# A change to a kernel

A Trainium2 kernel in raw Bass. Each change is traced through the code before it is run; then its result is given, and at the end why.

## The inputs

From the reference program:

~~~python
kernel_name = 'mk_decoder_postln_d4_seqx_r8_480f0d'
~~~

The reference program's inputs, by name, type and shape:

~~~text
x: float32 [8, 256, 256]
ctx_2048: float32 [8, 64, 256]
mask_BxS2_bk0: bool [8, 64]
L0_attn_W_qkv: float32 [768, 256]
L0_attn_b_qkv: float32 [768]
L0_attn_W_out: float32 [256, 256]
L0_attn_b_out: float32 [256]
L0_xattn_Wq: float32 [256, 256]
L0_xattn_bq: float32 [256]
L0_xattn_Wkv: float32 [256, 512]
L0_xattn_bkv: float32 [512]
L0_xattn_Wp: float32 [256, 256]
L0_xattn_bp: float32 [256]
L0_ffn_w1: float32 [704, 256]
L0_ffn_w2: float32 [704, 256]
L0_ffn_w3: float32 [256, 704]
L1_attn_w_qkv: float32 [5120, 256]
L1_attn_w_o: float32 [256, 2048]
L1_attn_q_norm_w: float32 [128]
L1_attn_q_norm_b: float32 [128]
L1_attn_k_norm_w: float32 [128]
L1_attn_k_norm_b: float32 [128]
L1_xattn_wq: float32 [256, 256]
L1_xattn_bq: float32 [256]
L1_xattn_wkv: float32 [512, 256]
L1_xattn_bkv: float32 [512]
L1_xattn_wp: float32 [256, 256]
L1_xattn_bp: float32 [256]
L1_ffn_w1: float32 [1024, 256]
L1_ffn_g1: float32 [256]
L1_ffn_w2: float32 [1024, 256]
L1_ffn_g2: float32 [256]
L1_ffn_w3: float32 [256, 1024]
L1_ffn_g3: float32 [1024]
L2_attn_Wq: float32 [256, 256]
L2_attn_Wk: float32 [256, 256]
L2_attn_Wv: float32 [256, 256]
L2_attn_Wo: float32 [256, 256]
L2_attn_rms_w: float32 [256]
L2_xattn_Wq: float32 [256, 256]
L2_xattn_Wg: float32 [256, 256]
L2_xattn_bg: float32 [256]
L2_xattn_Wkv: float32 [512, 256]
L2_xattn_Wo: float32 [256, 256]
L2_ffn_gate_w: float32 [1024, 256]
L2_ffn_gate_b: float32 [1024]
L2_ffn_val_w: float32 [1024, 256]
L2_ffn_val_b: float32 [1024]
L2_ffn_out_w: float32 [256, 1024]
L2_ffn_out_b: float32 [256]
L3_attn_Wq: float32 [256, 4096]
L3_attn_Wk: float32 [256, 512]
L3_attn_Wv: float32 [256, 512]
L3_attn_Wo: float32 [4096, 256]
L3_attn_q_norm_w: float32 [128]
L3_attn_k_norm_w: float32 [128]
L3_ffn_w_gate: float32 [1024, 256]
L3_ffn_w_up: float32 [1024, 256]
L3_ffn_w_down: float32 [256, 1024]
~~~

## The kernel

This version passes the check below. Parts that the changes do not touch are left out, as marked.

~~~python
from contextlib import ExitStack
import numpy as np
import concourse.bass as bass
from concourse import mybir
P = 128
SEQS = 8
TOK = 256
TT = TOK // P
DM = 256
KC = DM // P
CTX = 64
HEADS = 16
DH = DM // HEADS
PAD = 32
PCH = HEADS * PAD // P
# ... lines 16 to 28 left out
AX = mybir.AxisListType
BLOBS = [
# ... lines 31 to 54 left out
class Views(dict):
    def __init__(self, tile, entries):
        at = 0
# ... lines 58 to 66 left out
class Counted:
    def __init__(self, eng, own):
        self.eng, self.own, self.count = eng, own, {}
    def __call__(self, ins, sem=None, free=False):
        sem = self.own if sem is None else sem
        ins.then_inc(sem, 1)
        self.count[id(sem)] = self.count.get(id(sem), 0) + 1
        if not free:
            self.eng.wait_ge(sem, self.count[id(sem)])
class Core:
    def __init__(self, nc, ctx):
# ... lines 78 to 81 left out
        self.X = self.sb("X", [P, (SEQS + 2) * TT, DM])
        self.const = self.sb("const", [P, width(CONSTS)])
        self.k = Views(self.const, CONSTS)
        self.idb = self.sb("idb", [P, P], BF16)
# ... lines 86 to 96 left out
        self.oT = self.sb("oT", [P, KC, TOK])
# ... lines 98 to 101 left out
        self.ps = ctx.enter_context(nc.psum_tensor("ps", [P, 8, 512], F32))
        self.loaded = [ctx.enter_context(nc.semaphore(f"loaded_{name}")) for name, _ in BLOBS]
    def sb(self, name, shape, dt=F32):
        return self.ctx.enter_context(self.nc.sbuf_tensor("s_" + name, shape, dt))
    def bank(self, n, dt=F32):
        b = self.ps[:, n, :]
        return b if dt is F32 else b.bitcast(dt)
class Sublayer:
    def __init__(self, core, n):
# ... lines 111 to 116 left out
        (self.x_copied, self.xT_made, self.xT_ready, self.y_made, self.var_ready, self.rstd_ready,
         self.vec_step, self.on_ready, self.oT_made, self.oT_ready, self.y_read) = self.sem(
# ... lines 119 to 124 left out
    def sb(self, name, shape, dt=F32):
        return self.ctx.enter_context(self.nc.sbuf_tensor(f"{self.tag}_{name}", shape, dt))
    def sem(self, *names):
        new = [self.ctx.enter_context(self.nc.semaphore(f"{self.tag}_{name}")) for name in names]
        self.sems += new
        return new
# ... lines 131 to 139 left out
    def pe_turn_x(self, pe, bank=0, t=0):
# ... lines 141 to 147 left out
    def act_xT(self, a, bank=0, t=0):
        c = self.core
        a.wait_ge(self.xT_made, t + 1)
        a.copy(c.XT[:], c.bank(bank).rearrange("p (k t) -> p k t", k=KC)).then_inc(self.xT_ready, 1)
# ... lines 152 to 162 left out
    def pe_project_on(self, pe, w, bank=1, t=0, tiles=range(TT)):
# ... lines 164 to 170 left out
    def act_oT(self, a, turn_bank=2, t=0):
        c = self.core
        a.wait_ge(self.oT_made, t + 1)
        a.copy(c.oT[:], c.bank(turn_bank).rearrange("p (k t) -> p k t", k=KC)).then_inc(self.oT_ready, 1)
    def vec_norm(self, v, i, bank, bias=None, apart=False):
# ... lines 176 to 198 left out
    def vec_norm_scale(self, v, at, t=0):
# ... lines 200 to 205 left out
    def vec_add_y(self, v, at, bank, bias, t=0):
# ... lines 207 to 248 left out
        last = pe.matmul(out, lhs(k), rhs(k), start=(k == 0), stop=(k == n - 1))
    return last
def causal_scores(pe, c, bank, q, k, K=slice(0, P)):
# ... lines 252 to 255 left out
        last = pe.matmul(out[:, j * P:(j + 1) * P], c.idb[:], c.causal[:], start=False, stop=True)
# ... lines 257 to 261 left out
def sublayer_l0_attn(core, n, prefetch):
    nc, c = core.nc, core
    PAIRS = HEADS // 2
    U = SEQS * PAIRS
# ... lines 266 to 281 left out
    with Sublayer(core, n) as S:
        w = S.w
        qT = S.sb("qT", [P, 2, 2, KC, TOK])
        kT = S.sb("kT", [P, 2, KC, TOK])
# ... lines 286 to 289 left out
        nmx = S.sb("negmax", [P, 4, TT, 2])
        ri = S.sb("rsums", [P, TT, HEADS])
        Xb = c.Xc
        (xb_ready, side_made, side_act, side_vec, scores_made, max_ready, exp_ready, turned, first_ready, second_ready,
         o_made, o_ready) = S.sem("xb_ready", "side_made", "side_act", "side_vec", "scores_made", "max_ready", "exp_ready",
# ... lines 295 to 300 left out
        def pe_side(pe, x):
            what, i = x
            m = number[x]
            if m:
                pe.wait_ge(side_act, act_through(steps[m - 1]))
                pe.wait_ge(side_vec, vec_through(steps[m - 1]))
# ... lines 307 to 310 left out
            elif what in ("Q", "K"):
                at = 0 if what == "Q" else KC
# ... lines 313 to 332 left out
            last.then_inc(side_made, 1)
        def act_side(a, x):
# ... lines 335 to 337 left out
            a.wait_ge(side_made, number[x] + 1)
# ... lines 339 to 345 left out
            last.then_inc(side_act, 1)
        def vec_side(v, x):
# ... lines 348 to 351 left out
            e.wait_ge(side_made, number[x] + 1)
# ... lines 353 to 370 left out
        with nc.Block() as block:
# ... lines 372 to 375 left out
            def _(pe):
                def scores(p):
                    i, m, ch, e = quad(p)
                    if p % PAIRS == 0:
                        pe.wait_ge(side_act, act_through(("K", i)))
                        pe.wait_ge(side_vec, vec_through(("Q", i)))
                    if p >= 2:
                        pe.wait_ge(exp_ready, p - 1)
# ... lines 384 to 392 left out
                    last.then_inc(scores_made, 1)
                def turn(p):
                    pe.wait_ge(exp_ready, p + 1)
                    if p:
                        pe.wait_ge(first_ready, p)
                        pe.wait_ge(second_ready, p)
                    for x in range(2):
                        last = turn_probs(pe, c.bank(4 + x), pr[:, p % 4, x, :], c.k["ident"])
                    last.then_inc(turned, 1)
                def values(q):
# ... lines 403 to 405 left out
                    if m == 0:
                        pe.wait_ge(side_vec, vec_through(("V", i)))
# ... lines 408 to 414 left out
                    last.then_inc(o_made, 1)
# ... lines 416 to 428 left out
            def _(a):
                def exps(p):
                    a.wait_ge(max_ready, p + 1)
                    if p >= 4:
                        a.wait_ge(turned, p - 3)
# ... lines 434 to 438 left out
                    last.then_inc(exp_ready, 1)
                def take_first(p):
                    a.wait_ge(turned, p + 1)
                    if p >= 4:
                        a.wait_ge(o_made, p // 2 - 1)
                    a.copy(prT[:, p // 2 % 2, 2 * (p % 2), :], c.bank(4)[:, 0:3 * P]).then_inc(first_ready, 1)
                def take_out(q):
                    a.wait_ge(o_made, q + 1)
                    a.copy(OT[:, q // 4 % 2, q % 4, :], c.bank(6)[:, 0:TOK]).then_inc(o_ready, 1)
# ... lines 448 to 460 left out
            def _(eng):
                v = Counted(eng, S.vec_step)
                def maxima(p):
                    eng.wait_ge(scores_made, p + 1)
                    s = c.ps[:, 2 * (p % 2):2 * (p % 2) + 2, :]
                    v(eng.tensor_reduce(nmx[:, p % 4, 0, :], s[:, :, 0:P], AX.X, ALU.max, negate=True), free=True)
                    v(eng.tensor_reduce(nmx[:, p % 4, 1, :], s[:, :, P:3 * P], AX.X, ALU.max, negate=True), max_ready, free=True)
                def take_second(p):
                    eng.wait_ge(turned, p + 1)
                    if p >= 4:
                        eng.wait_ge(o_made, p // 2 - 1)
# ... lines 472 to 474 left out
                for b in range(2):
                    for j in range(TT):
                        v(eng.memset(heads_of(V[:, b, j, :])[:, :, DH:DH + 1], 1.0), free=True)
                for x in steps[:4]:
                    vec_side(v, x)
                for s in SLOTS:
# ... lines 481 to 486 left out
                    i = s // PAIRS - 1
                    if s % PAIRS == 7 and i >= 0:
                        S.vec_norm_scale(v, i + 1, i)
            @block.gpsimd
            def _(g):
                g.wait_ge(S.loaded, 16)
                for i in range(SEQS):
                    if i:
                        g.wait_ge(side_vec, vec_through(("Y", i - 1)))
# ... lines 496 to 501 left out
def quantize_heads(v, x, am, sc, inv, tmp):
    e = v.eng
    v(e.tensor_reduce(am, heads_of(x), AX.X, ALU.max, apply_absolute_value=True))
    v(e.tensor_scalar(sc, am, 1.0 / 127.0, 1e-8, ALU.mult, ALU.max))
    v(e.reciprocal(inv, sc))
    v(e.tensor_tensor(heads_of(tmp), heads_of(x), spread(inv, DH), ALU.mult))
    v(e.tensor_scalar(tmp, tmp, MAGIC, MAGIC, ALU.add, ALU.subtract))
def sublayer_l0_cross(core, n, prefetch):
    nc, c = core.nc, core
    KEYS = SEQS * CTX
    KT = KEYS // P
    ROWS = 4 * DH
    QCH = HEADS * ROWS // P
    PAIRS = TT * HEADS // 2
# ... lines 516 to 522 stand in the diff
    for s in SLOTS:
        if s % PAIRS in STEP_AT:
            what, ahead = STEP_AT[s % PAIRS]
            i = s // PAIRS + ahead
            if 0 <= i < SEQS:
                step_at[s] = (what, i)
                steps.append((what, i))
    number = {x: m for m, x in enumerate(steps)}
    BY_ACT, BY_VEC = ("X", "T0", "T1", "oT"), ("Q", "Y")
    def act_through(x):
# ... lines 533 to 548 stand in the diff
        ks = S.sb("kscale", [P, 2, HEADS])
        rq = S.sb("rq", [P, TT, HEADS * ROWS], BF16)
        kT = S.sb("kT", [P, QCH, KEYS], BF16)
        qT = S.sb("qT", [P, 2, QCH, TOK], BF16)
        vT = S.sb("vT", [P, KC, KEYS])
        V = S.sb("V", [P, KT, DM], BF16)
# ... lines 555 to 571 stand in the diff
        K_TURN_BANK = (6, 0, 6, 1)
        def parts(j):
            return rq[:, j, :].rearrange("p (h r d) -> p r h d", h=HEADS, r=4)
        def turn_rows(pe, bank, j):
            for ch in range(QCH):
                last = pe.transpose(c.bank(bank, BF16)[:, ch * P:(ch + 1) * P], rq[:, j, ch * P:(ch + 1) * P], c.idb[:])
            return last
        def rows_of(bank):
            return c.bank(bank, BF16).rearrange("p (c t) -> p c t", c=QCH)
        def place(p):
            b, r = p // PAIRS, p % PAIRS
            return b, r // (PAIRS // TT), r % (PAIRS // TT)
        def pe_side(pe, x):
            what, i = x
            m = number[x]
            if m:
                pe.wait_ge(side_act, act_through(steps[m - 1]))
                pe.wait_ge(side_vec, vec_through(steps[m - 1]))
# ... lines 590 to 596 left out
            elif what in ("T0", "T1"):
                j = int(what[1])
                pe.wait_ge(q_parts, TT * i + j + 1)
                last = turn_rows(pe, 7, j)
            elif what == "oT":
# ... lines 602 to 605 left out
            else:
                for j in range(TT):
                    last = project(pe, halves[:, j, :], lambda k: c.oT[:, k, j * P:(j + 1) * P], lambda k: w["wp"][:, k, :])
            last.then_inc(side_made, 1)
        def act_side(a, x):
# ... lines 611 to 613 left out
            a.wait_ge(side_made, number[x] + 1)
            if what == "X":
                last = a.copy(c.XT[:], halves)
            elif what == "oT":
                last = a.copy(c.oT[:], halves)
            else:
                j = int(what[1])
                last = a.copy(qT[:, i % 2, :, j * P:(j + 1) * P], rows_of(7))
            last.then_inc(side_act, 1)
        def vec_side(v, x):
# ... lines 624 to 627 left out
            e.wait_ge(side_made, number[x] + 1)
            if what == "Q":
                if i:
                    e.wait_ge(q_parts, TT * i)
                v(e.tensor_tensor(row[:], halves, over(w["bq"], TT), ALU.add), side_vec)
                v(e.tensor_reduce(am[:], heads_of(flat(row[:]), 2 * HEADS), AX.X, ALU.max, apply_absolute_value=True))
                v(e.tensor_scalar(qs[:, i % 2, :], am[:], DH ** -0.5 / 127.0, 1e-8, ALU.mult, ALU.max))
                v(e.reciprocal(inv[:], qs[:, i % 2, :]))
                v(e.tensor_scalar(inv[:], inv[:], DH ** -0.5, None, ALU.mult), q_scaled)
            else:
                e.wait_ge(xb_ready, i + 1)
                v(e.tensor_tensor(c.R[:], Xb[:], halves, ALU.add), side_vec)
                S.vec_norm_stats(v)
        def pool_q(p, i):
            g = p.eng
            g.wait_ge(q_scaled, i + 1)
            if i:
                g.wait_ge(side_made, number["T1", i - 1] + 1)
            else:
                g.wait_ge(k_turned, KT)
            p(g.tensor_tensor(heads_of(flat(tmp[:]), 2 * HEADS), heads_of(flat(row[:]), 2 * HEADS), spread(inv[:], DH), ALU.mult))
            p(g.tensor_scalar(tmp[:], tmp[:], MAGIC, MAGIC, ALU.add, ALU.subtract))
            for j in range(TT):
                for part in range(3):
                    p(g.tensor_copy(parts(j)[:, part], heads_of(tmp[:, j, :])), q_parts if part == 2 else None, free=True)
        with nc.Block() as block:
# ... lines 654 to 659 stand in the diff
                    b, j, m = place(p)
                    if p == 0:
                        pe.wait_ge(kT_ready, KT)
# ... lines 663 to 698 stand in the diff
                for t in range(KT):
                    project(pe, c.bank(t)[:, 0:DM], lambda k: ctxT[:, k, t * P:(t + 1) * P],
                            lambda k: w["wk"][:, k, :]).then_inc(k_made, 1)
                for f in range(KC):
                    project(pe, c.bank(4 + f), lambda k: w["wv"][:, k, f * P:(f + 1) * P],
                            lambda k: ctxT[:, k, :]).then_inc(v_made, 1)
                for x in steps[:2]:
                    pe_side(pe, x)
                for t in range(KT):
# ... lines 708 to 712 left out
                pe.wait_ge(k_rows, KT)
                for t in range(KT):
                    for f in range(KC):
                        last = pe.transpose(c.bank(2 + t // 2)[:, (t % 2) * DM + f * P:(t % 2) * DM + (f + 1) * P],
                                            vT[:, f, t * P:(t + 1) * P], c.k["ident"])
                    if t % 2:
                        last.then_inc(v_turned, 1)
                for x in steps[2:4]:
                    pe_side(pe, x)
# ... lines 722 to 729 stand in the diff
                        values(s - VALUE_LAG)
            @block.scalar
            def _(a):
                def exps(p):
                    b, j, m = place(p)
                    a.wait_ge(max_ready, p + 1)
                    if p >= 3:
# ... lines 737 to 750 stand in the diff
                    a.activation(vT[:, f, :], c.bank(4 + f), ACT.Identity, bias=w["bv"][:, f:f + 1]).then_inc(vT_ready, 1)
                act_side(a, steps[0])
                for f in range(KC):
                    a.wait_ge(v_scaled, f + 1)
                    a.activation(vT[:, f, :], vT[:, f, :], ACT.Identity, bias=c.magic[:, 0:1], scale=vsc[:, f, 2:3]).then_inc(v_round, 1)
                for t in range(KT):
                    a.wait_ge(k_turned, t + 1)
                    a.copy(kT[:, :, t * P:(t + 1) * P], rows_of(K_TURN_BANK[t])).then_inc(kT_ready, 1)
                for x in steps[1:4]:
                    act_side(a, x)
# ... lines 761 to 768 stand in the diff
            def _(eng):
                v = Counted(eng, S.vec_step)
# ... lines 771 to 786 stand in the diff
                    if b:
                        eng.wait_ge(side_act, act_through(("oT", b - 1)))
                    v(eng.tensor_tensor(heads_of(flat(c.On[:]), 2 * HEADS), heads_of(c.bank(6), 2 * HEADS), spread(ri[:], DH), ALU.mult), o_read)
                    eng.sem_inc(S.on_ready, 1)
                eng.wait_ge(S.loaded, 16)
                for t in range(KT):
                    x = kx[:, t % 2, :]
                    eng.wait_ge(k_made, t + 1)
                    if t >= 2:
# ... lines 796 to 798 left out
                    v(eng.tensor_tensor(heads_of(x), heads_of(tmp[:, 0, :]), spread(ks[:, 0, :], DH), ALU.mult), k_rows)
                for f in range(KC):
                    eng.wait_ge(vT_ready, f + 1)
                    a_, s_, i_ = (vsc[:, f, x:x + 1] for x in range(3))
                    v(eng.tensor_reduce(a_, vT[:, f, :], AX.X, ALU.max, apply_absolute_value=True))
                    v(eng.tensor_scalar(s_, a_, 1.0 / 127.0, 1e-8, ALU.mult, ALU.max))
                    v(eng.reciprocal(i_, s_), v_scaled)
                vec_side(v, steps[1])
                for f in range(KC):
                    v(eng.tensor_scalar(w["wp"][:, f, :], w["wp"][:, f, :], vsc[:, f, 1:2], None, ALU.mult))
                for t in range(0, KT, 2):
                    eng.wait_ge(v_turned, t // 2 + 1)
                    v(eng.tensor_scalar(flat(V[:, t:t + 2, :]), c.bank(2 + t // 2), MAGIC, None, ALU.subtract), v_ready)
                    eng.sem_inc(v_ready, 1)
# ... lines 813 to 820 stand in the diff
                    if i >= 0 and s % PAIRS == VALUE_LAG - 1:
                        outputs(i)
                    if i >= 0 and s % PAIRS == 13:
                        S.vec_norm_scale(v, i + 1, i)
            @block.gpsimd
            def _(g):
                p = Counted(g, pool_step)
# ... lines 828 to 834 stand in the diff
                    x = kx[:, t % 2, :]
                    g.wait_ge(k_rows, t + 1)
                    if t >= 2:
                        g.wait_ge(k_turned, t - 1)
                    for part in range(3):
                        o = parts(t % 2)[:, part]
                        p(g.tensor_copy(o, heads_of(x)))
# ... lines 842 to 845 left out
                for s in SLOTS:
                    if 0 <= s - 1 < U:
                        steps_of(s - 1)
                    i = s // PAIRS
                    if s % PAIRS == 2 and i + 1 < SEQS:
                        pool_q(p, i + 1)
                    if i and s % PAIRS == 8:
                        if i > 1:
                            g.wait_ge(side_vec, vec_through(("Y", i - 2)))
                        g.tensor_tensor(Xb[:], c.X[:, i * TT:(i + 1) * TT, :], over(w["bp"], TT), ALU.add).then_inc(xb_ready, 1)
                    if i and s % PAIRS == 11:
                        S.pool_rstd(g, i - 1)
        S.clear()
def mean_abs(S, parts, count, tot, mean, junk):
    nc, c = S.nc, S.core
    M = len(parts)
    sums_ready, last_sum_ready, sums_made = S.sem("sums_ready", "last_sum_ready", "sums_made")
# ... lines 863 to 869 left out
    def vector(v):
        e = v.eng
        e.wait_ge(S.loaded, 16)
        for m, part in enumerate(parts[:-1]):
            v(e.tensor_reduce(tot[:, m:m + 1], part, AX.X, ALU.add, apply_absolute_value=True), sums_ready)
# ... lines 875 to 877 left out
def ternary_weights(S, parts, outs, scale, inv):
    c = S.core
    inv_ready, part_rounded = S.sem("inv_ready", "part_rounded")
    def scalar(a):
        a.wait_ge(inv_ready, 1)
        for m, part in enumerate(parts):
            if m:
                a.activation(part, part, ACT.Identity, bias=c.magic[:, 0:1], scale=inv[:, m:m + 1]).then_inc(part_rounded, 1)
    def vector(v):
        e = v.eng
        v(e.reciprocal(inv[:, 0:len(parts)], scale[:, 0:len(parts)]), inv_ready)
# ... lines 889 to 896 left out
def flat(ap):
    return ap.rearrange("p a b -> p (a b)")
def sublayer_l0_ffn(core, n, prefetch):
# ... lines 900 to 903 left out
    with Sublayer(core, n) as S:
# ... lines 905 to 908 left out
        gates_made, sig_ready, h_ready = S.sem("gates_made", "sig_ready", "h_ready")
        parts = [flat(w["w1"]), flat(w["w2"]), flat(w["w3"])]
        mean_pe, mean_act, mean_vec = mean_abs(S, parts, F704 * DM, tot, mean, flat(hT[:, 0])[:, 0:parts[2].shape[1]])
# ... lines 912 to 1018 left out
def sublayer_ternary_ffn(core, n, prefetch, kind):
# ... lines 1020 to 1027 left out
    with Sublayer(core, n) as S:
# ... lines 1029 to 1050 left out
        (tanh_ready, ln_ready, xi_ready, xi_turned, xiT_ready, xsum_ready, xmean_ready, xrr_ready,
         gu_made, pre_ready, silu_ready, gu_used, hsum_ready, hmean_ready, hrr_ready, u_ready, u_turned, uT_ready, had_made,
         hscale_ready, hround_ready, hi_ready, hi_turned, hiT_ready, y_tile) = S.sem(
# ... lines 1054 to 1060 left out
        with nc.Block() as block:
# ... lines 1062 to 1068 left out
            def _(a):
# ... lines 1070 to 1072 left out
                if norms:
                    a.wait_ge(tanh_ready, 1)
                    for m, part in enumerate(parts):
                        a.activation(part, part, ACT.Tanh, scale=inv[:, m:m + 1]).then_inc(tanh_ready, 1)
                    a.activation(lnp[:, 0:3], mean[:, 0:3], ACT.Ln, bias=c.ones[:, 0:1]).then_inc(ln_ready, 1)
                    a.activation(lnm[:, 0:3], mean[:, 0:3], ACT.Ln, bias=c.ones[:, 0:1], scale=-1.0).then_inc(ln_ready, 1)
# ... lines 1079 to 1095 left out
        def whole(v, out, scratch, sem, free=False):
            v(v.eng.tensor_scalar(out, scratch, MAGIC, levels - 1.0 if hadamard else levels, ALU.subtract, ALU.min), sem, free)
        def row(t):
            return c.X[:, TT + t, :]
        with nc.Block() as block:
# ... lines 1101 to 1161 left out
            def _(a):
# ... lines 1163 to 1166 left out
                def silu(t, hf):
# ... lines 1168 to 1171 left out
                    else:
# ... lines 1173 to 1175 left out
                        a.activation(gt[:, g % 2, :], c.bank(1 + 2 * (g % 2)), ACT.Silu,
                                     scale=f[:, t, 0:1]).then_inc(silu_ready, 1)
                if norms:
                    square_input(0)
                for s in range(NT + 3):
# ... lines 1181 to 1185 left out
                    if hadamard and 2 <= s < NT + 2:
                        a.wait_ge(u_turned, s - 1)
                        a.copy(flat(uT[:]), c.ps[:, 5:7, :].rearrange("p a b -> p (a b)")).then_inc(uT_ready, 1)
                    if s >= 3:
                        a.wait_ge(hi_turned, s - 2)
                        a.copy(hiT[:, (s - 3) % 2, :], c.bank(7, BF16)).then_inc(hiT_ready, 1)
# ... lines 1192 to 1204 left out
                    if 2 <= s < NT + 2:
# ... lines 1206 to 1210 left out
                        a.activation(qh[:], x, ACT.Identity, bias=c.magic[:, 0:1],
                                     scale=rc[:, s - 2, 2:3]).then_inc(hround_ready, 1)
# ... lines 1213 to 1344 left out
def sublayer_l1_cross(core, n, prefetch):
    nc, c = core.nc, core
    HC = HEADS // KC
    PAIRS = HEADS // 2
    VW = 2 * DH + 2
    U = TT * KC
    NS = SEQS
    with Sublayer(core, n) as S:
# ... lines 1353 to 1357 left out
        kT = S.sb("kT", [P, KC, SEQS + 1, CTX])
# ... lines 1359 to 1361 left out
        qT = S.sb("qT", [P, 2, KC, TOK])
        pr = S.sb("pr", [P, 2, HC * CTX])
        pT = S.sb("pT", [P, 2, HC * CTX])
# ... lines 1365 to 1368 left out
        (w_ready, w_turned, w_taken, ctx_ready, kv_made, xq_ready, q_made, q_ready, kd_ready, vd_ready, scores_made, diff_ready,
         exp_ready, turned, turned_ready, o_made, o_read) = S.sem(
            "w_ready", "w_turned", "w_taken", "ctx_ready", "kv_made", "xq_ready", "q_made", "q_ready", "kd_ready", "vd_ready",
            "scores_made", "diff_ready", "exp_ready", "turned", "turned_ready", "o_made", "o_read")
        def quantize_rows(v, out, x, sem):
# ... lines 1374 to 1379 left out
            for k in range(TT):
                v(e.tensor_scalar(out[:, k, :], tmp[:, k, :], MAGIC, sc[:, k:k + 1], ALU.subtract, ALU.mult), sem, free=k == 0)
# ... lines 1382 to 1399 left out
        def pool_keys_values(g, b, at):
# ... lines 1401 to 1403 left out
            g.tensor_copy(Vd[:, b].rearrange("p g c -> p (g c)"), Vall[:, at].rearrange("p g c -> p (g c)")).then_inc(vd_ready, 1)
        rows = [w["wq"][:, t:t + 1, :] for t in range(KC)] + [w["wp"][:, t:t + 1, :] for t in range(KC)]
        with nc.Block() as block:
# ... lines 1407 to 1459 left out
            def _(a):
                for t in range(len(rows)):
                    a.wait_ge(w_turned, t + 1)
                    out = (wqT if t < KC else wpT)[:, :, (t % KC) * P:(t % KC + 1) * P]
                    a.copy(out, c.bank(6 + t % 2)[:, 0:KC * P].rearrange("p (k t) -> p k t", k=KC)).then_inc(w_taken, 1)
# ... lines 1465 to 1475 left out
        with nc.Block() as block:
            @block.tensor
            def _(pe):
                def scores(u):
# ... lines 1480 to 1485 left out
                    pe.matmul(c.bank(4 + u % 2), qT[:, b % 2, ch, j * P:(j + 1) * P], kd[:, b % 2, ch].rearrange("p h m -> p (h m)"),
                              start=True, stop=True).then_inc(scores_made, 1)
                def turn(u):
                    pe.wait_ge(exp_ready, u + 1)
                    if u:
                        pe.wait_ge(turned_ready, u)
                    for g in range(4):
                        last = pe.transpose(c.bank(3)[:, g * P:(g + 1) * P], pr[:, u % 2, g * P:(g + 1) * P], c.k["ident"])
                    last.then_inc(turned, 1)
                def values(u):
                    b, j, ch = u // U, u // KC % TT, u % KC
                    pe.wait_ge(turned_ready, u + 1)
                    if b and u % U == 0:
                        pe.wait_ge(vd_ready, b)
                        pe.wait_ge(o_read, b)
# ... lines 1501 to 1504 left out
                    last.then_inc(o_made, 1)
# ... lines 1506 to 1526 left out
            def _(a):
                def take(u):
                    a.wait_ge(turned, u + 1)
                    if u >= 2:
                        a.wait_ge(o_made, u - 1)
                    a.copy(pT[:, u % 2, :], c.bank(3)).then_inc(turned_ready, 1)
                for u in range(NS * U + 1):
                    b, r = u // U, u % U
                    if u < NS * U:
                        a.wait_ge(diff_ready, u + 1)
                        a.activation(pr[:, u % 2, :], pr[:, u % 2, :], ACT.Exp).then_inc(exp_ready, 1)
# ... lines 1538 to 1544 left out
            def _(eng):
                v = Counted(eng, S.vec_step)
                def differences(u):
                    eng.wait_ge(scores_made, u + 1)
                    s_ = c.bank(4 + u % 2).rearrange("p (h m) -> p h m", h=HC)
                    v(eng.tensor_reduce(mx[:, u % U, :], s_, AX.X, ALU.max))
                    if u >= 2:
                        eng.wait_ge(turned, u - 1)
                    v(eng.tensor_tensor(pr[:, u % 2, :].rearrange("p (h m) -> p h m", h=HC), s_, spread(mx[:, u % U, :], CTX),
                                        ALU.subtract), diff_ready, free=True)
                def outputs(b):
                    eng.wait_ge(o_made, U * (b + 1))
# ... lines 1557 to 1563 left out
                    eng.sem_inc(o_read, 1)
# ... lines 1565 to 1582 left out
            def _(g):
                for b in range(NS):
                    if b:
                        g.wait_ge(scores_made, U * b)
                        g.wait_ge(o_made, U * b)
# ... lines 1588 to 1591 left out
def sublayer_grouped_attn(core, n, prefetch, kind):
    nc, c = core.nc, core
    gated = kind == "L1A"
    H = 16 if gated else 32
    KV, REP = 4, H // 4
    NG = H // 4
    HALF = WIDE // 2
    U = SEQS * H
# ... lines 1600 to 1612 left out
    before = {(i, g): tasks[k - 1][1:] if k else None for k, (_, i, g) in enumerate(tasks)}
# ... lines 1614 to 1633 left out
    with Sublayer(core, n) as S:
# ... lines 1635 to 1652 left out
        qT = S.sb("qT", [P, 2, 4, TOK])
        kT = S.sb("kT", [P, 2, KV, TOK])
        V = S.sb("V", [P, 2, TT, KV * WIDE])
        if gated:
            at = width(BLOBS[n + 1][1])
# ... lines 1658 to 1661 left out
        nmx, sm, ri = (S.sb(x, [P, H, TT]) for x in ("negmax", "sums", "rsums"))
        (v_made, v_ready, rows_made, sq_ready, stat_ready, pow_ready, nmr_ready, normed,
         rot_ready, side_made, side_taken, scores_made, max_ready, exp_ready, probs_ready, probs_turned, probsT_ready,
         o_made, o_used, part_made, part_added) = S.sem(
# ... lines 1666 to 1687 left out
        def pe_side(pe, x):
# ... lines 1689 to 1708 left out
            last.then_inc(side_made, 1)
        def act_side(a, x):
            what, i, g, b = x
            a.wait_ge(side_made, side_order[x] + 1)
            if what == "X":
                a.copy(XT(i)[:].rearrange("p k t -> p (k t)"), c.bank(2)).then_inc(side_taken, 1)
            elif what == "half":
                dst = kT[:, i % 2] if g == "K" else qT[:, g % 2]
                a.copy(dst[:, 2 * b:2 * b + 2, :].rearrange("p h t -> p (h t)"), c.bank(2)).then_inc(side_taken, 1)
            else:
                if i:
                    a.wait_ge(o_used, (i - 1) * H + g + 2)
                a.activation(GT[:, g:g + 2, :].rearrange("p h t -> p (h t)"), c.bank(2), ACT.Tanh, scale=0.5).then_inc(side_taken, 1)
# ... lines 1722 to 1731 left out
        def act_norm(a, i, g, j):
# ... lines 1733 to 1736 left out
            for s in range(4):
                last = a.activation(qn[:, j, s * P:(s + 1) * P], c.bank(j)[:, s * P:(s + 1) * P], ACT.Identity,
                                    scale=rstd[:, j, 4 * slot(g) + s:4 * slot(g) + s + 1], bias=nmr[:, j, s:s + 1])
            last.then_inc(normed, 1)
        def act_take_values(a, i, j):
            a.wait_ge(v_made, TT * i + j + 1)
            a.copy(V[:, i % 2, j, :], c.bank(j)).then_inc(v_ready, 1)
# ... lines 1744 to 1766 left out
        def vec_rotate(v, i, g, j):
# ... lines 1768 to 1773 left out
            if r >= 2:
                pi, pg = turned_tasks[r - 2]
                e.wait_ge(side_made, side_order["half", pi, pg, 1] + 1)
# ... lines 1777 to 1795 left out
        with nc.Block() as block:
# ... lines 1797 to 1800 left out
            def _(pe):
                def scores(u):
# ... lines 1803 to 1806 left out
                    if u >= 2:
                        pe.wait_ge(max_ready, u - 1)
                    bank = c.bank(4 + u % 2)
                    pe.matmul(bank[:, 0:P], qT[:, g % 2, s, 0:P], kT[:, i % 2, h // REP, 0:P], start=True, stop=True)
                    pe.matmul(bank[:, P:3 * P], qT[:, g % 2, s, P:TOK], kT[:, i % 2, h // REP, :], start=True,
                              stop=True).then_inc(scores_made, 1)
                def turn(u):
                    pe.wait_ge(probs_ready, u + 1)
                    if u:
                        pe.wait_ge(probsT_ready, u)
                    turn_probs(pe, c.bank(6), pr[:, u % 4, :], c.k["ident"]).then_inc(probs_turned, 1)
                def values(u):
# ... lines 1819 to 1826 left out
                    pe.matmul(c.bank(7)[:, P:TOK], V[:, i % 2, 1, d], prT[:, u % 2, TOK:TOK + P], start=False,
                              stop=True).then_inc(o_made, 1)
# ... lines 1829 to 1854 left out
            def _(a):
                def exps(u):
                    a.wait_ge(max_ready, u + 1)
# ... lines 1858 to 1860 left out
                    for j in range(TT):
                        cols = slice(0, P) if j == 0 else slice(P, 3 * P)
                        last = a.activation(pr[:, u % 4, cols], ms[:, u % 2, cols], ACT.Exp, bias=nmx[:, h, j:j + 1],
                                            scale=-1.0, accum_out=sm[:, h, j:j + 1])
                    last.then_inc(exp_ready, 1)
                def take_probs(u):
                    a.wait_ge(probs_turned, u + 1)
                    if u >= 2:
                        a.wait_ge(o_made, u - 1)
                    a.copy(prT[:, u % 2, :], c.bank(6)[:, 0:3 * P]).then_inc(probsT_ready, 1)
                def take_out(u):
                    a.wait_ge(o_made, u + 1)
                    if u >= 4:
                        a.wait_ge(part_made, u - 3)
                    a.copy(OT[:, u % 4, :], c.bank(7)[:, 0:TOK]).then_inc(o_used, 1)
# ... lines 1876 to 1895 left out
            def _(eng):
                v = Counted(eng, S.vec_step)
                def maxima(u):
# ... lines 1899 to 1902 left out
                    eng.wait_ge(scores_made, u + 1)
                    if u >= 2:
                        eng.wait_ge(exp_ready, u - 1)
                    s = c.bank(4 + u % 2)
                    for j in range(TT):
                        cols = slice(0, P) if j == 0 else slice(P, 3 * P)
                        last = eng.tensor_tensor_reduce(
                            out=ms[:, u % 2, cols], in0=s[:, cols], in1=hidden[:, P - j * P:2 * P],
                            scale=-1.0 if gated else nrs[:, j, 4 + h:5 + h], scalar=3e38, op0=ALU.add, op1=ALU.min,
# ... lines 1912 to 1915 left out
                def normalize(u):
                    eng.wait_ge(exp_ready, u + 1)
# ... lines 1918 to 1923 left out
                def take_out(u):
                    i, h = u // H, u % H
                    eng.wait_ge(o_made, u + 1)
# ... lines 1927 to 1985 left out
def sublayer_l2_attn(core, n, prefetch):
    nc, c = core.nc, core
    HALF = DH // 2
    U = HEADS // 2
    NS = SEQS
    with Sublayer(core, n) as S:
# ... lines 1992 to 1996 left out
        qT = S.sb("qT", [P, 2, 2, PCH, TOK])
# ... lines 1998 to 2004 left out
        (qk_made, v_made, v_ready, rp_ready, decayed, turned, turned_ready, kv_made, kv_ready, scores_made, sd_ready, o_made,
         o_ready, var2_ready, rs_ready) = S.sem(
# ... lines 2007 to 2027 left out
        def act_v(a, b, t=0):
            a.wait_ge(v_made, t + 1)
            for j in range(TT):
                a.copy(heads_of(V[:, b, j, :])[:, :, 0:DH], heads_of(c.bank(1)[:, j * DM:(j + 1) * DM])).then_inc(v_ready, 1)
# ... lines 2032 to 2035 left out
        def pe_piece(pe, x, t=0):
# ... lines 2037 to 2043 left out
            for ch in range(2 if x < 4 else PCH):
                for j in range(TT if x < 4 else 1):
                    src = rp[:, x // 2, j, (x % 2 * 2 + ch) * P:(x % 2 * 2 + ch + 1) * P] if x < 4 else qr[:, ch * P:(ch + 1) * P]
                    at = ch * TOK + j * P if x < 4 else ch * P
                    last = pe.transpose(bank[:, at:at + P], src, c.k["ident"])
            last.then_inc(turned, 1)
        def act_piece(a, b, x, t=0):
            a.wait_ge(turned, 5 * t + x + 1)
            dst = qT[:, b, x // 2, x % 2 * 2:x % 2 * 2 + 2, :] if x < 4 else qd[:]
            a.copy(dst.rearrange("p c t -> p (c t)"), c.bank((6, 2)[x % 2])).then_inc(turned_ready, 1)
# ... lines 2054 to 2078 left out
        def vec_sum(v, at, t=0):
# ... lines 2080 to 2123 left out
        with nc.Block() as block:
            @block.tensor
            def _(pe):
# ... lines 2127 to 2129 left out
                def scores(u):
# ... lines 2131 to 2135 left out
                    at, chunks = heads(u)
# ... lines 2137 to 2141 left out
                    last.then_inc(scores_made, 1)
                def values(u):
                    b = u // U
                    at, chunks = heads(u)
# ... lines 2146 to 2159 left out
                    last.then_inc(o_made, 1)
# ... lines 2161 to 2188 left out
            def _(a):
                def take_outputs(m):
                    a.wait_ge(o_made, 4 * m + 4)
# ... lines 2192 to 2211 left out
            def _(eng):
                v = Counted(eng, S.vec_step)
                def decay(u):
                    eng.wait_ge(scores_made, u + 1)
                    if u >= 3:
                        eng.wait_ge(o_made, u - 2)
# ... lines 2218 to 2261 left out
def sublayer_l2_cross(core, n, prefetch):
    nc, c = core.nc, core
    HC = HEADS // KC
    CW = P + HC
    NS = SEQS
    with Sublayer(core, n) as S:
# ... lines 2268 to 2271 left out
        KV = S.sb("KV", [P, 2, KC, CW])
# ... lines 2273 to 2276 left out
        (kv_made, k_min, k_exp, k_ready, sum_made, sum_ready, kv_copied, q_made, q_min, q_exp, q_ready, g_made, g_sum, g_ready,
         o_made) = S.sem(
            "kv_made", "k_min", "k_exp", "k_ready", "sum_made", "sum_ready", "kv_copied", "q_made", "q_min", "q_exp", "q_ready", "g_made",
            "g_sum", "g_ready", "o_made")
        with nc.Block() as block:
# ... lines 2282 to 2285 left out
            def _(pe):
# ... lines 2287 to 2292 left out
                for s_ in range(SEQS):
                    at = slice(CTX * (s_ % 2), CTX * (s_ % 2) + CTX)
# ... lines 2295 to 2301 left out
            def _(a):
                for m in range(SEQS // 2):
                    a.wait_ge(k_min, m + 1)
                    a.activation(ke[:, m], km[:, m], ACT.Exp).then_inc(k_exp, 1)
# ... lines 2306 to 2433 left out
def sublayer_l3_cross(core, n, prefetch):
    nc, c = core.nc, core
    NS = SEQS
    with Sublayer(core, n) as S:
# ... lines 2438 to 2445 left out
        pT = S.sb("pT", [CTX, TT, P])
        nmx, sm, ri = (S.sb(x, [P, 2, TT]) for x in ("negmax", "sums", "rsums"))
        ci_ready, scores_made, max_ready, exp_ready, turned, turned_ready = S.sem(
# ... lines 2449 to 2678 left out
def kernel(**inputs):
# ... lines 2680 to 2690 left out
    def blob(entries, part):
        flat = [np.asarray(part[name]).reshape(P, -1) if name in part else np.zeros((P, columns(shape)), np.float32)
# ... lines 2693 to 2705 left out
~~~

## The check

Each version is built for the chip and then run in the instruction-level simulator with its race detector on. The run must end, and the outputs must be finite and agree with the reference within bounds. A version can fail by a data race, a semaphore race, a deadlock, NaN or inf, wrong values, a read of memory that it has not written, or a refusal by the build. The simulator fills memory that was never written with NaN and refuses most reads of bytes that still belong to an earlier tile.

## Change 1, to the kernel above

~~~diff
--- before.py
+++ after.py
@@ -516,7 +516,7 @@
     U = SEQS * PAIRS
     SLOTS = range(U + PAIRS)
     LN255 = float(np.log(255.0))
-    TURN_LAG, VALUE_LAG = 3, 5
+    VALUE_LAG = 6
     STEP_AT = {0: ("X", 1), 1: ("Q", 1), 6: ("T0", 1), 7: ("T1", 1), 9: ("oT", -1), 10: ("Y", -1)}
     steps = [("X", 0), ("Q", 0), ("T0", 0), ("T1", 0)]
     step_at = {}
@@ -533,16 +533,10 @@
         return sum(y[0] in BY_ACT for y in steps[:number[x] + 1])
     def vec_through(x):
         return sum(y[0] in BY_VEC for y in steps[:number[x] + 1])
-    def by_vec(p):
-        return p % 2 == 1
-    def act_turns(p):
-        return (p + 1) - (p + 1) // 2
-    def vec_turns(p):
-        return (p + 1) // 2
     with Sublayer(core, n) as S:
         w = S.w
         row = S.sb("row", [P, TT, DM])
-        kx = S.sb("kx", [P, 2, DM])
+        kx = c.oT
         tmp = S.sb("tmp", [P, TT, DM])
         am, inv = (S.sb(x, [P, 2 * HEADS]) for x in ("am", "inv"))
         qs = S.sb("qscale", [P, 2, 2 * HEADS])
@@ -555,17 +549,17 @@
         vsc = S.sb("vsc", [P, KC, 4])
         pf = S.sb("pf", [P, 3, 2, KEYS])
         ph = S.sb("ph", [P, 4, 2, KEYS], BF16)
-        pT = S.sb("pT", [P, 3, 2, KEYS], BF16)
+        pT = S.sb("pT", [P, 4, 2, KEYS], BF16)
         nmx, nms = (S.sb(x, [P, 4, 2]) for x in ("negmax", "bias"))
         sm = S.sb("sums", [P, 2, 2 * HEADS])
         ri = S.sb("rsums", [P, 2 * HEADS])
         Xb = c.Xc
         (k_made, k_rows, k_parts, k_turned, kT_ready, v_made, vT_ready, v_scaled, v_round, v_turned, v_ready, zeroed, xb_ready,
          q_scaled, q_parts, side_made, side_act, side_vec, scores_made, max_ready, exp_ready, steps_ready, turned,
-         act_turned, vec_turned, o_made, o_read, pool_step) = S.sem(
+         o_made, o_read, pool_step) = S.sem(
             "k_made", "k_rows", "k_parts", "k_turned", "kT_ready", "v_made", "vT_ready", "v_scaled", "v_round", "v_turned",
             "v_ready", "zeroed", "xb_ready", "q_scaled", "q_parts", "side_made", "side_act", "side_vec", "scores_made",
-            "max_ready", "exp_ready", "steps_ready", "turned", "act_turned", "vec_turned", "o_made", "o_read", "pool_step")
+            "max_ready", "exp_ready", "steps_ready", "turned", "o_made", "o_read", "pool_step")
         ctxT = c.k["cT"].rearrange("p k b m -> p k (b m)")
         side = c.bank(7)
         halves = side.rearrange("p (j d) -> p j d", j=2)
@@ -654,6 +648,11 @@
             @block.sync
             def _(sp):
                 prefetch(sp)
+                for p in range(U):
+                    sp.wait_ge(steps_ready, p + 1)
+                    if p >= 4:
+                        sp.wait_ge(o_made, p - 3)
+                    sp.dma_start_transpose(out=pT[:, p % 4].rearrange("p x (t q) -> p (x t) q", q=P), in_=flat(ph[:, p % 4])).then_inc(turned, 16)
             @block.tensor
             def _(pe):
                 def scores(p):
@@ -663,36 +662,21 @@
                         pe.wait_ge(v_ready, KT)
                     if p % PAIRS == 0:
                         pe.wait_ge(side_act, act_through(("T1", b)))
-                    if p >= 2:
-                        pe.wait_ge(exp_ready, p - 1)
+                    if p >= 3:
+                        pe.wait_ge(exp_ready, p - 2)
                     for x in range(2):
                         r = slice(ROWS * x, ROWS * x + ROWS)
-                        last = pe.matmul(c.bank(2 * (p % 2) + x), qT[r, b % 2, m, j * P:(j + 1) * P], kT[r, m, :], start=True, stop=True)
+                        last = pe.matmul(c.bank(2 * (p % 3) + x), qT[r, b % 2, m, j * P:(j + 1) * P], kT[r, m, :], start=True, stop=True)
                     last.then_inc(scores_made, 1)
-                def turn(p):
-                    pe.wait_ge(steps_ready, p + 1)
-                    if p >= 2:
-                        if by_vec(p - 2):
-                            pe.wait_ge(vec_turned, vec_turns(p - 2))
-                        else:
-                            pe.wait_ge(act_turned, act_turns(p - 2))
-                    o = c.bank(4 + p % 2, BF16)
-                    for x in range(2):
-                        for t in range(KT):
-                            last = pe.transpose(o[:, x * KEYS + t * P:x * KEYS + (t + 1) * P], ph[:, p % 4, x, t * P:(t + 1) * P], c.idb[:])
-                    last.then_inc(turned, 1)
                 def values(p):
                     b, j, m = place(p)
-                    if by_vec(p):
-                        pe.wait_ge(vec_turned, vec_turns(p))
-                    else:
-                        pe.wait_ge(act_turned, act_turns(p))
+                    pe.wait_ge(turned, 16 * (p + 1))
                     if b and p % PAIRS == 0:
                         pe.wait_ge(o_read, b)
                     for x in range(2):
                         h = 2 * m + x
                         for t in range(KT):
-                            last = pe.matmul(c.bank(6)[:, j * DM + h * DH:j * DM + (h + 1) * DH], pT[:, p % 3, x, t * P:(t + 1) * P],
+                            last = pe.matmul(c.bank(6)[:, j * DM + h * DH:j * DM + (h + 1) * DH], pT[:, p % 4, x, t * P:(t + 1) * P],
                                              V[:, t, h * DH:(h + 1) * DH], start=(t == 0), stop=(t == KT - 1))
                     last.then_inc(o_made, 1)
                 pe.wait_ge(S.loaded, 16)
@@ -722,8 +706,6 @@
                 for s in SLOTS:
                     if s < U:
                         scores(s)
-                    if 0 <= s - TURN_LAG < U:
-                        turn(s - TURN_LAG)
                     if s in step_at:
                         pe_side(pe, step_at[s])
                     if 0 <= s - VALUE_LAG < U:
@@ -737,14 +719,9 @@
                         a.wait_ge(steps_ready, p - 2)
                     for x in range(2):
                         at = j * HEADS + 2 * m + x
-                        last = a.activation(pf[:, p % 3, x, :], c.bank(2 * (p % 2) + x), ACT.Exp, scale=qs[:, b % 2, at:at + 1],
+                        last = a.activation(pf[:, p % 3, x, :], c.bank(2 * (p % 3) + x), ACT.Exp, scale=qs[:, b % 2, at:at + 1],
                                             bias=nms[:, p % 4, x:x + 1], accum_out=sm[:, b % 2, at:at + 1])
                     last.then_inc(exp_ready, 1)
-                def take(p):
-                    a.wait_ge(turned, p + 1)
-                    if p >= 3:
-                        a.wait_ge(o_made, p - 2)
-                    a.copy(flat(pT[:, p % 3]), c.bank(4 + p % 2, BF16)).then_inc(act_turned, 1)
                 a.wait_ge(S.loaded, 16)
                 for f in range(KC):
                     a.wait_ge(v_made, f + 1)
@@ -761,8 +738,6 @@
                 for s in SLOTS:
                     if s < U:
                         exps(s)
-                    if 0 <= s - TURN_LAG < U and not by_vec(s - TURN_LAG):
-                        take(s - TURN_LAG)
                     if s in step_at:
                         act_side(a, step_at[s])
             @block.vector
@@ -771,16 +746,11 @@
                 def maxima(p):
                     b, j, m = place(p)
                     eng.wait_ge(scores_made, p + 1)
-                    v(eng.tensor_reduce(nmx[:, p % 4, :], c.ps[:, 2 * (p % 2):2 * (p % 2) + 2, :], AX.X, ALU.max, negate=True))
+                    v(eng.tensor_reduce(nmx[:, p % 4, :], c.ps[:, 2 * (p % 3):2 * (p % 3) + 2, :], AX.X, ALU.max, negate=True))
                     for x in range(2):
                         at = j * HEADS + 2 * m + x
                         v(eng.tensor_scalar(nms[:, p % 4, x:x + 1], nmx[:, p % 4, x:x + 1], qs[:, b % 2, at:at + 1], LN255,
                                             ALU.mult, ALU.add), max_ready if x else None, free=True)
-                def take(p):
-                    eng.wait_ge(turned, p + 1)
-                    if p >= 3:
-                        eng.wait_ge(o_made, p - 2)
-                    v(eng.tensor_copy(flat(pT[:, p % 3]), c.bank(4 + p % 2, BF16)), vec_turned, free=True)
                 def outputs(b):
                     v(eng.reciprocal(ri[:], sm[:, b % 2]))
                     eng.wait_ge(o_made, PAIRS * (b + 1))
@@ -813,8 +783,6 @@
                 for s in SLOTS:
                     if s < U:
                         maxima(s)
-                    if 0 <= s - TURN_LAG < U and by_vec(s - TURN_LAG):
-                        take(s - TURN_LAG)
                     if s in step_at:
                         vec_side(v, step_at[s])
                     i = s // PAIRS - 1
@@ -828,7 +796,7 @@
                 def steps_of(u):
                     g.wait_ge(exp_ready, u + 1)
                     if u >= 4:
-                        g.wait_ge(turned, u - 3)
+                        g.wait_ge(turned, 16 * (u - 3))
                     p(g.tensor_scalar(ph[:, u % 4], pf[:, u % 3], MAGIC, MAGIC, ALU.add, ALU.subtract), steps_ready, free=True)
                 p(g.memset(rq[:], 0.0))
                 for t in range(KT):
~~~

### Trace

1. The hunks, in order.
- Constants: `TURN_LAG` goes and `VALUE_LAG` becomes 6.
- Helpers `by_vec`, `act_turns`, `vec_turns` go. `kx` becomes an alias of `c.oT`.
- `pT` goes from 3 to 4 slots. Semaphores `act_turned` and `vec_turned` go.
- SP: a loop of U = 128 `dma_start_transpose` from `ph[:, p % 4]` to `pT[:, p % 4]`, each adding 16 to `turned`.
- PE scores: bank pair `2 * (p % 3)`, waiting on `exp_ready` p-2 from p = 3. `turn` goes. `values` waits `turned` 16(p+1) and reads `pT[:, p % 4]`.
- ACT: `exps` reads the new bank pair; `take` goes.
- DVE: `maxima` reads the new pair; `take` goes.
- Pool: `steps_of` waits `turned` at 16(u-3).

2. `VALUE_LAG = 6`: does `outputs` still come at the right slot? PAIRS = 2*16//2 = 16. The last `values` of batch 0, p = 15, runs at s = 21. `outputs(0)` runs at s % 16 == 5 with i = 0, so s = 21, and waits `o_made` 16. `values(16)` at s = 22 waits `o_read` 1. In the last batch, values(127) runs at s = 133 and outputs(7) at s = 133; SLOTS ends at 143. The "oT" step follows at slot 9. The lag agrees.

3. `kx = c.oT`: shapes are [128, 2, 256] F32 both ways. The vector writes `kx` at startup, and Pool reads it with `p(g.tensor_copy(o, heads_of(x)))`. The next writer under the other name is `a.copy(c.oT[:], halves)`, first at s = 25 because its `ahead` is -1. ACT reaches it after exps(25), which needs scores, and scores(0) waits `kT_ready` KT. `kT_ready` follows `k_turned`, the transposes of the rows Pool copied out of `kx`. The PE wait that ties those transposes to Pool's copies is among the left-out lines 708 to 712. Pool itself also runs its key loop before `steps_of(0)`, which exps(3) waits for, so s = 25 is well behind. No clash here. Space: `kx` gives up 2 KiB a partition and `pT` gains 2*512*2 = 2 KiB, a net of zero.

4. Score banks: p = 0, 1, 2, 3 use pairs (0,1), (2,3), (4,5), (0,1). scores(3) waits `exp_ready` 1, so exps(0) has finished; exps(0) waited `max_ready` 1, which follows the maxima reads. p = 127 uses 127 % 3 = 1, banks 2 and 3, after exps(124). The startup users of banks 4 and 5 are the value projections, read by the `vT_ready` activations. scores(0) waits `v_ready` KT: two trips of two increments give 4, after the `v_turned` transposes of `vT`. Banks 2 and 3 of those transposes are read by the same `v_ready` instructions. Bank 6 holds values and bank 7 the side work. No collision.

5. Small rings: `nms[:, p % 4]` at p = 4 overwrites slot 0; scores(4) waited exps(1), and ACT is FIFO, so exps(0) is past. `pf[:, p % 3]` is guarded by `a.wait_ge(steps_ready, p - 2)`, that is step p-3. Both hold.

6. Transpose operand: `flat(ph[:, p % 4])` is [128, 1024] BF16; the output view is [128, 8, 128], grouping x and t, which are contiguous. Block (x, t) of the output should hold keys on partitions and queries along the row, which is what `pT[:, p % 4, x, t * P:(t + 1) * P]` needs as the stationary operand. The Trainium skill limits a DMA transpose to HWDGE, a two-byte dtype, an SBUF destination and partitions in multiples of 16; all are met. All the new transposes are on SP, so they form one stream. The builder's handling of the 3-D output cannot be settled from the printed lines.

7. Could it deadlock? DMA p needs `o_made` p-3, which is values(p-4). Step u needs DMA u-4. At PE slot s, scores(s) needs exps(s-3), which needs steps(s-6), which needs DMA s-10, which needs values(s-14), issued in slot s-8. values(s-6) needs DMA s-6, hence steps(s-6) and values(s-10). All of it points backward. For s = 22: T0 of batch 2 comes before values(16), and `o_read` 1 comes from DVE's slot 21. There is no cycle.

8. Who counts `turned`? The waits are `pe.wait_ge(turned, 16 * (p + 1))` and `g.wait_ge(turned, 16 * (u - 3))`. Each needs a particular transpose to be complete. Is transpose p complete before p+1 adds anything? SP's waits before p+1 are `steps_ready` p+2 and, from p+1 = 4, `o_made` p-2. Neither speaks of transpose p.

9. First trips. Pool runs steps 0, 1, 2, 3 with no wait on `turned`; step 4 is the first, waiting 16. Once steps 0 and 1 are done, SP issues transposes 0 and 1 with nothing between. values(0) on PE waits `turned` 16 at s = 6; it is not in front of transpose 1, since SP waits for `o_made` only from p = 4. So 0, 1, 2 and 3 may all be in flight on one semaphore.

10. Middle trip p = 50. Transpose 50 waits `o_made` 47, so values(46) is done. values(46) waited `turned` 16*47 = 752, which by count covers transposes 0 to 46. Transposes 47, 48, 49 and 50 can be outstanding together. values(47) waits 768. That total can be met by part of 47's increments together with some from 48 to 50.

11. Does issue on one queue order the increments? The Trainium skill's DMA page says completion is not FIFO per issuing engine: each participating SDMA engine posts its own +1 when its share lands. It names this very case: two DMAs in flight on one semaphore let a wait for 16(k+1) pass before DMA k has landed, and it asks for one semaphore per in-flight slot. Here there are four slots and one semaphore.

12. Does another wait close it? `values(p)` has only `turned` and, at p % 16 == 0 past batch 0, `o_read`. `steps_of(u)` has `exp_ready` and `turned`. `exp_ready` depends on steps, not on any transpose of the last four. On Pool, a wait met early lets step 4 overwrite `ph[:, 0]` while transpose 0 still reads it; on PE, `pT[:, 0]` could be read before it is full. The data hazard is a consequence of the ambiguous count. The last trip, p = 127, waits 2048, the full total, and is sound; earlier ones are not.

13. Weighing: the aliasing, the bank rotation, the lags and the liveness close. What remains is `turned`, shared by up to four unordered DMAs, whose thresholds different increments can meet. It is present from the first waits, on values(0) and steps_of(4). The forecast is a semaphore race. The remaining doubt is whether the detector takes one queue's transposes as ordered, in which case the version would probably pass.

Verdict before the run: it fails with a semaphore race (chance of passing: 27 in 100).

### Result

The version failed with a semaphore race.

~~~text
SemaphoreRace: PE (I-3975) waits for semaphore $171 L0X_turned >= 16, which can be met by SP (I-3457) (incremented it to 16) and also by SP (I-3459) (incremented it to 32): on hardware the wait may pass after either.
~~~

## Trying a fix

Step 11 found this fault: `L0X_turned` >= 16 in `values(0)` can be met by I-3457 or I-3459, transposes 0 and 1. Four slots need four semaphores. Separately, losing the DVE `take(127)` leaves `outputs(7)` reading `sm` unordered with `exps(125)` to `exps(127)`, so its `o_made` wait moves first.

~~~diff
--- before.py
+++ after.py
@@ -561,4 +561,5 @@
             "v_ready", "zeroed", "xb_ready", "q_scaled", "q_parts", "side_made", "side_act", "side_vec", "scores_made",
             "max_ready", "exp_ready", "steps_ready", "turned", "o_made", "o_read", "pool_step")
+        turned = [turned] + S.sem("turned1", "turned2", "turned3")
         ctxT = c.k["cT"].rearrange("p k b m -> p k (b m)")
         side = c.bank(7)
@@ -653,5 +654,5 @@
                     if p >= 4:
                         sp.wait_ge(o_made, p - 3)
-                    sp.dma_start_transpose(out=pT[:, p % 4].rearrange("p x (t q) -> p (x t) q", q=P), in_=flat(ph[:, p % 4])).then_inc(turned, 16)
+                    sp.dma_start_transpose(out=pT[:, p % 4].rearrange("p x (t q) -> p (x t) q", q=P), in_=flat(ph[:, p % 4])).then_inc(turned[p % 4], 16)
             @block.tensor
             def _(pe):
@@ -671,5 +672,5 @@
                 def values(p):
                     b, j, m = place(p)
-                    pe.wait_ge(turned, 16 * (p + 1))
+                    pe.wait_ge(turned[p % 4], 16 * (p // 4 + 1))
                     if b and p % PAIRS == 0:
                         pe.wait_ge(o_read, b)
@@ -753,6 +754,6 @@
                                             ALU.mult, ALU.add), max_ready if x else None, free=True)
                 def outputs(b):
+                    eng.wait_ge(o_made, PAIRS * (b + 1))
                     v(eng.reciprocal(ri[:], sm[:, b % 2]))
-                    eng.wait_ge(o_made, PAIRS * (b + 1))
                     if b:
                         eng.wait_ge(side_act, act_through(("oT", b - 1)))
@@ -797,5 +798,5 @@
                     g.wait_ge(exp_ready, u + 1)
                     if u >= 4:
-                        g.wait_ge(turned, 16 * (u - 3))
+                        g.wait_ge(turned[u % 4], 16 * (u // 4))
                     p(g.tensor_scalar(ph[:, u % 4], pf[:, u % 3], MAGIC, MAGIC, ALU.add, ALU.subtract), steps_ready, free=True)
                 p(g.memset(rq[:], 0.0))
~~~

Transpose p+4 follows `values(p)` through `o_made` and `steps_of(p+4)` through `steps_ready`, so on each slot's semaphore its increments come after both waits for transpose p. `outputs(7)` now waits for `values(127)`, which follows `exps(127)` through the steps and the transpose. No wait is added that points forward. Three semaphores are added after the change removed two, one more than the passing version. The remaining risks are the order of the transposed blocks and another ordering that the removed `take` calls supplied. Chance of passing: 82 in 100.

The patched version passed the check.

The run confirms that four semaphores with `16 * (p // 4 + 1)` and `16 * (u // 4)` pass the check; the patched version was not run on a chip. This cures the fault and keeps SP's transposes and the four-slot rings. That the moved `o_made` wait was needed rests on the printed lines, since no run tested it alone. The printed lines show no further place to mend.

## Why change 1 failed

The Trainium skill's DMA page decides the case: a DMA's engines each post +1 independently, so a wait for 16(k+1) can pass before DMA k has landed while a later DMA on the same semaphore is in flight, and the page asks for one semaphore per in-flight slot. For DMA increments such as these, one that a wait does not count is safe only when ordered after the wait or after the increments that it counted. Before the change `turned` came from PE transposes, +1 each, on one engine that completes in order. On a chip the change's waits on the one shared `turned` could let `values` read an unfilled `pT` slot, or Pool overwrite `ph` still being read.

The trace in hindsight. The forecast was right. Steps 8 to 12 decided it: no SP wait names transpose p, and the first ambiguous wait is 16, as reported. Step 2 placed `outputs` without checking its read of `sm`, so step 13's claim that only `turned` remains is false. Step 3 leaned on left-out lines and step 6 left the 3-D output open; the patched version passes with both unchanged, which settles them for the check.

The trace missed a lost order. Before the patch `outputs(7)` at s = 133 read `sm[:, 1]` before its `o_made` wait. DVE's last order came from `maxima(127)`, through scores(127) and `exp_ready` 125, which reaches only exps(124). The removed vector `take(127)` used to order the last three. The moved wait orders them again through `values(127)`; `eng.wait_ge(exp_ready, PAIRS * (b + 1))` before that read, with the `o_made` wait left in its old place, would also order it. No run shown reports that race.

To carry over. When PE transposes become DMA transposes, check whether two can be in flight on one semaphore with cumulative waits. For each consumer deleted, list which other reads, such as `sm` here, its waits had ordered.
